# A change to a kernel

A Trainium2 kernel in raw Bass. Each change is traced through the code before it is run; then its result is given, and at the end why.

## The inputs

From the reference program:

~~~python
kernel_name = 'mk_gps_d2_gnn_r8_c6ac77'
~~~

The reference program's inputs, by name, type and shape:

~~~text
x: float32 [1250, 1024]
src: int32 [20000]
dst: int32 [20000]
edge_weight: float32 [20000]
L0_gnn_qmask: float32 [50, 60, 2]
L0_gnn_W1: float32 [1024, 512]
L0_gnn_b1: float32 [512]
L0_gnn_gate_w: float32 [4, 1024, 1]
L0_gnn_gate_b: float32 [4, 1]
L0_mix_Wq: float32 [1024, 1024]
L0_mix_bq: float32 [1024]
L0_mix_Wk: float32 [1024, 1024]
L0_mix_bk: float32 [1024]
L0_mix_Wv: float32 [1024, 1024]
L0_mix_bv: float32 [1024]
L0_mix_Wo: float32 [1024, 1024]
L0_mix_bo: float32 [1024]
L0_ffn_gate: float32 [1024, 8]
L0_ffn_experts_w1: float32 [8, 1024, 512]
L0_ffn_experts_w2: float32 [8, 512, 1024]
L0_ffn_experts_w3: float32 [8, 1024, 512]
L1_gnn_bias: float32 [1024]
L1_mix_q_w: float32 [1024, 1024]
L1_mix_q_b: float32 [1024]
L1_mix_k_w: float32 [1024, 1024]
L1_mix_k_b: float32 [1024]
L1_mix_v_w: float32 [1024, 1024]
L1_mix_v_b: float32 [1024]
L1_mix_o_w: float32 [1024, 1024]
L1_mix_o_b: float32 [1024]
L1_ffn_w_gate: int32 [384, 1024]
L1_ffn_w_up: int32 [384, 1024]
L1_ffn_w_down: int32 [1024, 384]
~~~

## The kernel

This version passes the check below. Parts that the changes do not touch are left out, as marked.

~~~python
from contextlib import contextmanager, ExitStack
import math
import numpy as np
import concourse.bass as bass
from concourse import mybir
F32, F32R, I32, U32, U16, BF16 = (mybir.dt.float32, mybir.dt.float32r, mybir.dt.int32, mybir.dt.uint32,
                                  mybir.dt.uint16, mybir.dt.bfloat16)
ALU = mybir.AluOpType
ACT = mybir.ActivationFunctionType
AX = mybir.AxisListType
P = 128
N = 1250
# ... lines 13 to 58 left out
class Phase:
    spent = []
    def __init__(self, nc, tag, wall=True):
        self.nc, self.tag, self.wall, self.ctx, self.sems = nc, tag, wall, ExitStack(), []
    def __enter__(self):
        return self
    def __exit__(self, *a):
        self.ctx.close()
        if a[0] is None:
            self.spent += self.sems
            if self.wall:
                self.nc.all_engine_barrier()
                self.nc.clear_and_free_semaphores(self.spent)
                self.nc.all_engine_barrier()
                self.spent.clear()
    def sem(self, n):
        self.sems.append(self.nc.alloc_semaphore(f"{self.tag}_{n}"))
        return self.sems[-1]
    def raises(self, n, order, each=1):
        return Signal(self.sem(n), order, each)
    def hand_on(self, *signals):
        self.sems = [t for t in self.sems if t not in [g.sem for g in signals]]
        return signals
    def take(self, *signals):
        self.sems += [g.sem for g in signals]
        return signals
    def sb(self, n, shape, d=F32):
        return self.ctx.enter_context(self.nc.sbuf_tensor(f"{self.tag}_{n}", shape, d))
    def banks(self, count):
        return [self.ctx.enter_context(self.nc.psum_tensor(f"{self.tag}_bank{i}", [P, 512], F32))
                for i in range(count)]
    def block(self):
        return Stream(self.nc)
    def branches(self):
        return self.ctx.enter_context(self.nc.Block())
# ... lines 94 to 234 left out
def sort_and_embed(nc, xh, xl, x_dram, w_dram, bias_dram, x1, res, dram, idx, pay, spill, raw, then, xa, kept, ps, room, place, lent, xb):
# ... lines 236 to 243 left out
    with Phase(nc, "em") as p:
# ... lines 245 to 301 left out
        py, pg = [ps[:, 4 + b] for b in range(2)], two_banks(ps, 6)
# ... lines 303 to 678 left out
def project(nc, tag, at, xh, xl, w_dram, base, out, raw, first, more, at_stored, base_stored, then, then_scale, xr, kept, ps, ar):
    SLOTS, MADE, BEGUN = 4, 4, 4
    with Phase(nc, tag) as p:
# ... lines 682 to 698 left out
        py = [two_banks(ps, 4 + 2 * b) for b in range(2)]
# ... lines 700 to 828 left out
def project_and_count(nc, tag, at, w_dram, bias_dram, res, dram, c16, first, more, at_stored, xr, halves, ps, ox, ar0):
    SLOTS, MADE, HB, HOT, PAIR = 4, 4, TC // 2, 3, 2
    UN = HB * HOME
    with Phase(nc, tag) as p:
# ... lines 833 to 862 left out
        py = [two_banks(ps, b) for b in (2, 0)]
# ... lines 864 to 1094 left out
def graph_overflow(nc, dram, c16, spill):
# ... lines 1096 to 1098 left out
    with Phase(nc, "gb") as p:
# ... lines 1100 to 1210 left out
def attention(nc, tag, xh, xl, at, w_dram, bq_dram, bkv_dram, softly, raw, first, then, xr, xr_free, kept, ps, begun, place, onto, beside=None, taken=(), room=None):
# ... lines 1212 to 1215 left out
    with Phase(nc, tag) as p:
# ... lines 1217 to 1708 left out
def graph_layer(nc, tag, g, cnt, dram, zero, seats, res, res_stored, rows, xn, gate_dram, gate, logits, given):
# ... lines 1710 to 1713 left out
    with Phase(nc, tag) as p:
# ... lines 1715 to 2097 left out
def route(nc, tag, g, res, gate, logits, seats, seat, answer, share, plan, rows, early, x_in, w_dram, exraw, given, blank):
    with Phase(nc, tag) as p:
# ... lines 2100 to 2106 left out
        scored, read = p.raises("scored", C[M:]), p.raises("read", PAIRS)
# ... lines 2108 to 2118 left out
        io, step, before, tri, ones, ident = (given[n_] for n_ in ("io", "step", "before", "tri", "ones", "ident"))
# ... lines 2120 to 2254 left out
                e.wait_ge(*ranked[q])
                e.tensor_tensor(place[:, pair], table[:, pair], first[:].unsqueeze(1).broadcast_to([TP, 2, EX]), ALU.add)
                d()
                for k in range(TOP):
                    e.tensor_tensor(picked[:, k, pair], hot[:, k, pair], place[:, pair], ALU.mult)
                d()
                e.tensor_reduce(seatf[:, :, pair], picked[:, :, pair], AX.X, ALU.add)
                d()
                e.tensor_copy(seat[0:TP, :, pair], seatf[:, :, pair]).then_inc(seated.sem)
            moments_of(5)
            moments_of(6)
            e.tensor_scalar(first[:], io[:], float(SEATS), None, ALU.mult)
            scale(5)
            scale(6)
            choose(0)
            moments_of(7)
            scale(7)
            give(0)
            choose(1)
            moments_of(8)
            scale(8)
            give(1)
            choose(2)
            moments_of(9)
            give(2)
            scale(9)
            choose(3)
            give(3)
            choose(4)
            give(4)
            e.tensor_tensor(df[:], top[:, :, 1], top[:, :, 0], ALU.subtract).then_inc(gap.sem)
            e.wait_ge(*totals["all"])
            e.tensor_copy(tiles[:], pt[0:TP, 0:EX])
            d()
            e.tensor_scalar(whole[:], tiles[:], float(P - 1), None, ALU.add)
            d()
            e.tensor_scalar(whole[:], whole[:], 7, None, ALU.arith_shift_right)
            d()
            e.tensor_copy(tiles[:], whole[:])
            d()
            e.tensor_tensor_scan(upto[:], tiles[:], tiles[:], 0.0, ALU.add, ALU.max)
            e.tensor_scalar(slack[:], tiles[:], -float(P), float(SEATS), ALU.mult, ALU.add)
            d()
            e.tensor_tensor(shift[:], upto[:], tiles[:], ALU.subtract)
            d()
            e.scalar_tensor_tensor(shift[:], shift[:], float(P), first[:], ALU.mult, ALU.subtract)
            d()
            e.tensor_tensor(place[:], place[:], shift[:].unsqueeze(1).broadcast_to([TP, TC, EX]), ALU.add)
            d()
            for k in range(TOP):
                e.tensor_tensor(picked[:, k], hot[:, k], place[:], ALU.mult)
            d()
            e.tensor_reduce(seatf[:], picked[:], AX.X, ALU.add)
            d()
            e.tensor_copy(answer[0:TP], seatf[:])
            tall = lambda t: t.unsqueeze(1).broadcast_to([TP, NTILE, EX])
            e.tensor_tensor(past[:], tall(upto[:]), step[:].unsqueeze(2).broadcast_to([TP, NTILE, EX]), ALU.is_le)
            d()
            e.tensor_tensor(jump[:], past[:], tall(slack[:]), ALU.mult)
            e.tensor_reduce(owner[:], past[:], AX.X, ALU.add)
            d()
            e.tensor_reduce(start[:], jump[:], AX.X, ALU.add)
            e.tensor_scalar(owner[:], owner[:], float(EX - 1), None, ALU.min)
            d()
            e.scalar_tensor_tensor(start[:], step[:], float(P), start[:], ALU.mult, ALU.add)
            d()
            e.tensor_copy(change[:, 0:1], owner[:, 0:1])
            e.tensor_tensor(change[:, 1:NTILE], owner[:, 1:NTILE], owner[:, 0:NTILE - 1], ALU.subtract)
            d()
            e.tensor_copy(plan[:, 0], start[0:1])
            e.tensor_scalar(plan[:, 1], owner[0:1], float(UNITS), None, ALU.mult)
            e.tensor_copy(plan[:, 2], change[0:1])
            e.wait_ge(*raised["raised"])
            e.tensor_scalar(sums[:], ex[:], 1.0, None, ALU.add)
            d()
            e.reciprocal(share[:, 0], sums[:])
            d()
            e.tensor_tensor(share[:, 1], share[:, 0], ex[:], ALU.mult)
        p.hand_on(*x_out, units_in)
    return x_out, units_in
def experts(nc, tag, seats, served, w_dram, plan, raw, units_in, xr, xr_free, raw_, then):
    RING = 6
    STEPS = range(NTILE + 1)
    with Phase(nc, tag) as p:
        T = range(NTILE)
        UP, DOWN = range(KC), range(KC, UNITS)
        line = [(i, u) for s in STEPS for i, part in ((s, UP), (s - 1, DOWN)) for u in part if 0 <= i < NTILE]
        turn = {unit: n for n, unit in enumerate(line)}
        loaded = [p.raises(f"loaded{u}", T, 16) for u in range(UNITS)]
        high = p.raises("high", line)
        low = p.raises("low", line)
        spent = p.raises("spent", line)
        p.take(units_in)
        ahead = Ahead(p, raw_, range(4))
        x_in = [p.raises(f"x_in{b}", range(b, NTILE, 2), 16) for b in range(2)]
        y_out = [p.raises(f"y_out{b}", range(b, NTILE, 2), 16) for b in range(2)]
        consts = p.raises("consts", ["one", "ident"])
        x_turned, x_high, x_low = (p.raises(n, T) for n in ("x_turned", "x_high", "x_low"))
        silu, hidden, h_turned, h_high, h_low = (p.raises(n, T) for n in ("silu", "hidden", "h_turned", "h_high", "h_low"))
        served_ = p.raises("served", T)
        wh, wl = p.sb("wh", [P, RING, D], F32R), p.sb("wl", [P, RING, D], F32R)
        xh, xl = p.sb("xh", [P, 2, KC, P], F32R), p.sb("xl", [P, 2, KC, P], F32R)
        sg, hf = p.sb("sg", [P, HID]), p.sb("hf", [P, HID])
        hh, hl = p.sb("hh", [P, HC, P], F32R), p.sb("hl", [P, HC, P], F32R)
        y = [xr[:, 2], p.sb("y", [P, D])[:]]
        ident = p.sb("ident", [P, P])
        pg, pu, ph = (p.ctx.enter_context(nc.psum_tensor(f"{tag}_{n}", [P, HID], F32)) for n in ("pg", "pu", "ph"))
        px = p.ctx.enter_context(nc.psum_tensor(f"{tag}_px", [P, KC, P], F32))
        py = p.ctx.enter_context(nc.psum_tensor(f"{tag}_py", [P, 2, HID], F32))
        block = p.block()
        def row(e, i):
            return e.value_load(plan[0:1, 0, i:i + 1], min_val=0, max_val=EX * SEATS + (SPARE - 1) * P)
        @block.sync
        def _(e):
            units, news = {}, {}
            def load_x(i):
                start = row(e, i)
                if i >= 2:
                    e.wait_ge(*x_turned[i - 2])
                e.dma_start(xr[:, i % 2], seats[bass.ds(start, P)]).then_inc(x_in[i % 2].sem, 16)
            def store_y(i):
                e.wait_ge(*served_[i])
                e.dma_start(served[i * P:(i + 1) * P], y[i % 2]).then_inc(y_out[i % 2].sem, 16)
            def load(i, u):
                if i:
                    e.wait_ge(*low[i - 1, u])
                e.dma_start(raw[u], w_dram[bass.ds(units[i] + u, 1)].rearrange("a p n -> p (a n)"),
                            **(dict(cond=news[i] > 0) if i or u < FIRST else {})).then_inc(loaded[u].sem, 16)
            for t in xr_free:
                e.wait_ge(*t.last())
            load_x(0)
            for s in range(NTILE + 2):
                if s < NTILE:
                    units[s] = e.value_load(plan[0:1, 1, s:s + 1], min_val=0, max_val=(EX - 1) * UNITS)
                    news[s] = e.value_load(plan[0:1, 2, s:s + 1], min_val=0, max_val=EX - 1)
                    if s == 0:
                        e.wait_ge(*units_in[FIRST - 1])
                    for u in UP[0:4]:
                        load(s, u)
                    if s + 1 < NTILE:
                        load_x(s + 1)
                    for u in UP[4:]:
                        load(s, u)
                if 1 <= s <= NTILE:
                    for u in DOWN:
                        load(s - 1, u)
                if s >= 2:
                    store_y(s - 2)
                if s == NTILE // 2:
                    for t in range(4):
                        ahead.load(e, then, t)
            e.wait_ge(*y_out[1].last())
        def make_low(e, unit):
            n = turn[unit]
            e.wait_ge(*high[unit])
            return e.tensor_tensor(wl[:, n % RING], raw[unit[1]], wh[:, n % RING].bitcast(F32), ALU.subtract)
        @block.gpsimd
        def _(e):
            identity(e, ident, consts)
        @block.tensor
        def _(e):
            e.wait_ge(*consts["ident"])
            def turn_x(i):
                e.wait_ge(*x_in[i % 2][i])
                if i:
                    e.wait_ge(*x_low[i - 1])
                for k in range(KC):
# ... lines 2422 to 2448 left out
                        turn_x(s + 1)
                    for k in UP[4:]:
                        up(s, k)
                if s:
                    e.wait_ge(*h_low[s - 1])
                    if s >= 2:
                        e.wait_ge(*served_[s - 2])
                    for u in DOWN:
                        down(s - 1, u)
                if s < NTILE:
                    e.wait_ge(*hidden[s])
                    for k in range(HC):
                        m = e.transpose(ph[:, k * P:(k + 1) * P], hf[:, k * P:(k + 1) * P], ident[:])
                    m.then_inc(h_turned.sem)
        @block.scalar
        def _(e):
            def make_high(unit):
                n = turn[unit]
                e.wait_ge(*loaded[unit[1]][unit[0]])
                if n >= RING:
                    e.wait_ge(*spent[line[n - RING]])
                e.activation(wh[:, n % RING], raw[unit[1]], ACT.Copy).then_inc(high.sem)
            def split_x(i):
                e.wait_ge(*x_turned[i])
                if i >= 2:
                    e.wait_ge(*spent[i - 2, KC - 1])
                e.activation(xh[:, i % 2], px[:], ACT.Copy).then_inc(x_high.sem)
            ahead = RING - 1
            for n in range(ahead):
                make_high(line[n])
                if n == 2:
                    split_x(0)
            for n, (i, u) in enumerate(line):
                if n + ahead < len(line):
                    make_high(line[n + ahead])
                if u == 3 and i + 1 < NTILE:
                    split_x(i + 1)
                if u == KC - 1:
                    e.wait_ge(*spent[i, u])
                    if i:
                        e.wait_ge(*hidden[i - 1])
                    e.activation(sg[:], pg[:], ACT.Silu).then_inc(silu.sem)
                    if i == 0:
                        e.wait_ge(*h_turned[i])
                        e.activation(flat(hh[:]), ph[:], ACT.Copy).then_inc(h_high.sem)
                if u == UNITS - 1:
                    if i >= 2:
                        e.wait_ge(*y_out[i % 2][i - 2])
                    e.wait_ge(*spent[i, u])
                    e.activation(y[i % 2], flat(py[:]), ACT.Copy).then_inc(served_.sem)
                    if i + 1 < NTILE:
                        e.wait_ge(*h_turned[i + 1])
                        e.activation(flat(hh[:]), ph[:], ACT.Copy).then_inc(h_high.sem)
        @block.vector
        def _(e):
            def split_x(i):
                e.wait_ge(*x_high[i])
                e.tensor_tensor(xl[:, i % 2], px[:], xh[:, i % 2].bitcast(F32), ALU.subtract).then_inc(x_low.sem)
            def split_h(i):
                e.wait_ge(*h_high[i])
                e.tensor_tensor(flat(hl[:]), ph[:], flat(hh[:]).bitcast(F32), ALU.subtract).then_inc(h_low.sem)
            ahead = RING - 1
            for n in range(ahead):
                make_low(e, line[n]).then_inc(low.sem)
                if n == 2:
                    split_x(0)
            for n, (i, u) in enumerate(line):
                if n + ahead < len(line):
                    make_low(e, line[n + ahead]).then_inc(low.sem)
                if u == 3 and i + 1 < NTILE:
                    split_x(i + 1)
                if u == KC - 1:
                    e.wait_ge(*silu[i])
                    if i:
                        e.wait_ge(*h_turned[i - 1])
                    e.tensor_tensor(hf[:], sg[:], pu[:], ALU.mult).then_inc(hidden.sem)
                    if i == 0:
                        split_h(i)
                if u == UNITS - 1 and i + 1 < NTILE:
                    split_h(i + 1)
        p.hand_on(*ahead.loaded, y_out[0])
    return ahead, y_out[0]
def serve(nc, tag, xh, xl, served, answer, share, w_dram, bias_dram, bias2_dram, res, raw, first, res_stored, then, xr, served_last, kept, ps, place):
    with Phase(nc, tag) as p:
        C, U = range(TC), range(KC)
        HALVES = [slice(0, D // 2), slice(D // 2, D)]
        n = Norm(p, rows=node_rows)
        got = [[p.raises(f"got{k}{b}", range(b, TC, 2), 16) for b in range(2)] for k in range(TOP)]
        x_in = [p.raises(f"x_in{b}", range(b, TC, 3), 32) for b in range(3)]
        x_out = [p.raises(f"x_out{b}", range(b, TC, 3), 32) for b in range(3)]
        ld, consts = p.raises("ld", ["bias", "bias2"], 16), p.raises("consts", ["one", "ident"])
        mixed = p.raises("mixed", C)
        normed, turned, high, low = (p.raises(n_, C) for n_ in ("normed", "turned", "high", "low"))
        done, summed, added = (p.raises(n_, C) for n_ in ("done", "summed", "added"))
        SLOTS = 4
        p.take(*first.loaded, *res_stored, served_last)
        w = Resident(p, KC, D, first.raw, SLOTS, first, kept, lent=[place])
        ahead, query = Ahead(p, raw, [2, 0, 1, 3]), Query(raw, place)
        spent, q_high, q_low, begun = (p.raises(n_, ["q"]) for n_ in ("spent", "q_high", "q_low", "begun"))
        warm = p.sb("warm", [P, 1])
        y = p.sb("y", [P, TOP, 2, D])
        xn = p.sb("xn", [P, 2, D])
        bias, bias2 = p.sb("bias", [P, D]), xn[:, 1]
        ident = p.sb("ident", [P, P])
        px = [two_banks(ps, 2 * b).rearrange("p (k n) -> p k n", n=P) for b in range(2)]
        py = [two_banks(ps, 4 + 2 * b) for b in range(2)]
        block = p.block()
        @block.sync
        def _(e):
            def load(c):
                if c >= 3:
                    e.wait_ge(*x_out[c % 3][c - 3])
                move(e, xr[:, c % 3], res[nodes(c)], x_in[c % 3].sem)
            for t in res_stored:
                e.wait_ge(*t.last())
            load(0)
            for u in range(SLOTS, SLOTS + 2):
                w.load(e, w_dram, u)
            load(1)
            for u in range(SLOTS + 2, KC):
                w.load(e, w_dram, u)
            e.wait_ge(*served_last.last())
            load(2)
            e.dma_start(bias[:], bias_dram.broadcast_to([P, D])).then_inc(ld.sem, 16)
            e.dma_start(bias2, bias2_dram.broadcast_to([P, D])).then_inc(ld.sem, 16)
            e.wait_ge(*w.low[KC - 1])
            for s in range(4):
                ahead.load(e, then, s)
            for c in C:
                e.wait_ge(*added[c])
                move(e, res[nodes(c)], xr[:, c % 3], x_out[c % 3].sem)
                if c + 3 < TC:
                    load(c + 3)
        @block.gpsimd
        def _(e):
            def gather(c):
                b = c % 2
                if c >= 2:
                    e.wait_ge(*mixed[c - 2])
                for k in range(TOP):
                    e.indirect_dma_start(y[:, k, b], None, served, bass.IndirectOffsetOnAxis(
                        answer[:, k, c:c + 1].bitcast(U32), 0)).then_inc(got[k][b].sem, 16)
            identity(e, ident, consts)
            e.wait_ge(*served_last.last())
            gather(0)
            for c in C[1:]:
                gather(c)
        @block.tensor
        def _(e):
            def turn(c):
                r, b = TP, c % 2
                e.wait_ge(*normed[c])
                if c >= 2:
                    e.wait_ge(*low[c - 2])
                for k in U:
                    m = e.transpose(px[b][:, k, 0:r], xn[0:r, b, k * P:(k + 1) * P], ident[0:r, 0:r])
                m.then_inc(turned.sem)
            e.wait_ge(*consts["ident"])
            turn(0)
            for c in C:
                r, b = TP, c % 2
                e.wait_ge(*low[c])
                if c >= 2:
                    e.wait_ge(*summed[c - 2])
                order = U if c < TC - 1 else [SLOTS, *(k for k in U if k != SLOTS)]
                for k in order:
                    if k == KC - 2 and 0 < c < TC - 1:
# ... lines 2616 to 2704 left out
def gated_mlp(nc, tag, xh, xl, up_dram, down_dram, hc, dtype, scale, res, out, raw, first, res_stored, xr, kept, ps, begun):
# ... lines 2706 to 2708 left out
    with Phase(nc, tag) as p:
# ... lines 2710 to 2958 left out
~~~

## The check

Each version is built for the chip and then run in the instruction-level simulator with its race detector on. The run must end, and the outputs must be finite and agree with the reference within bounds. A version can fail by a data race, a semaphore race, a deadlock, NaN or inf, wrong values, a read of memory that it has not written, or a refusal by the build. The simulator fills memory that was never written with NaN and refuses most reads of bytes that still belong to an earlier tile. The race detector takes semaphore waits and drains, with what follows from them, as order. Queue order serves between TensorE's matmuls and transposes, except in the row-tile case below; on another engine it does not order a compute instruction's write after an earlier compute instruction's read, whatever the distance. It also counts as data races, when nothing orders them, two engines on one PSUM bank and 32-partition quadrant, reads included; two matmuls from different row tiles of one tiling mode into one bank and quadrant; and two Pool instructions in which different Q7 cores both read or both write the same 16 partitions, the cores being counted from each operand's start partition. A wait on an engine's compute instruction covers its earlier compute instructions. Most reads of SBUF or PSUM bytes last written under another tensor's name are refused, padding included.

## Change 1, to the kernel above

~~~diff
--- before.py
+++ after.py
@@ -2529,7 +2529,7 @@
         p.hand_on(*ahead.loaded, y_out[0])
     return ahead, y_out[0]
 def serve(nc, tag, xh, xl, served, answer, share, w_dram, bias_dram, bias2_dram, res, raw, first, res_stored, then, xr, served_last, kept, ps, place):
-    with Phase(nc, tag) as p:
+    with Phase(nc, tag, wall=False) as p:
         C, U = range(TC), range(KC)
         HALVES = [slice(0, D // 2), slice(D // 2, D)]
         n = Norm(p, rows=node_rows)
~~~

### Trace

1. The diff has one hunk. It changes `with Phase(nc, tag) as p:` in `serve` to `with Phase(nc, tag, wall=False) as p:`. No access inside `serve` changes. Only `Phase.__exit__` behaves differently. It concerns all of `serve`'s scoped SBUF (`warm`, `y`, `xn`, `bias`, `ident`, and what `Resident` and `Norm` hold), the shared PSUM `ps`, and every semaphore not handed on.

2. The exit path. `self.ctx.close()` runs in both versions and gives the SBUF addresses back to the allocator. `self.spent += self.sems` also runs in both. Under `if self.wall:` stand `all_engine_barrier()`, `clear_and_free_semaphores(self.spent)`, a second `all_engine_barrier()`, and `self.spent.clear()`. All four now drop out for `serve`.

3. Are `serve`'s semaphores lost or cleared wrongly? `spent = []` is a class list, and `+=` extends it in place and binds the same object to the instance. The next walled phase therefore clears `serve`'s semaphores together with its own, between two barriers. Their names carry `tag`, so they stay distinct while alive. Since they are not freed, the next phase gets other numbers, so no stale count can meet its waits. This closes for C.

4. Do they run out? The printed `serve` raises 4 `got`, 3 `x_in`, 3 `x_out`, `ld`, `consts`, `mixed`, four of the `normed` group, three of the `done` group and four of the `spent` group. That is 24, plus taken ones and those of `Norm`, `Resident` and `Ahead`. The Trainium skill's overview gives 256 per NeuronCore. The next phase's total is not printed, but experts' printed list of roughly forty suggests room. No refusal is shown.

5. Deadlock? Removing barriers adds no wait, and the in-order streams of each engine keep their order. Each wait in `serve` still has its producer. This closes.

6. Which engine leaves `serve` early? The gpsimd stream is `identity(e, ident, consts)`, `e.wait_ge(*served_last.last())`, `gather(0)`, then `for c in C[1:]: gather(c)`. Every gather from c = 2 waits `mixed[c - 2]`. With N = 1250 over rows of TP, and `moments_of(9)` in `route` as the last chunk, TC = 10. The last gather, c = 9, waits only for `mixed[7]`. After issuing it, Pool has nothing more to do in the printed stream.

7. What remains then? Gather 9 must land in `y[:, k, 1]`, chunk 7 must still be normalised into `xn[:, 1]`, and chunks 8 and 9 must be mixed and normalised into `xn[:, 0]` and `xn[:, 1]`. TensorE must run `e.transpose(px[b][:, k, 0:r], xn[0:r, b, ...], ident[0:r, 0:r])` for all three, which reads `ident` eight times each. The projection into `py` and the additions follow, using `bias`. None of this is waited for by Pool.

8. Does that matter to the next phase? Every other phase header printed opens SBUF through the same `p.sb`, that is `nc.sbuf_tensor` entered on its own stack. After `ctx.close()`, the next phase is given the addresses of `y` (2·2·1024·4 = 16 KiB per partition, D = 1024 from `two_banks` and KC), `xn` (8 KiB), `bias`, `ident` and the resident weights. Pool's usual first work, as in `serve` and `experts`, is `identity(e, ident, consts)` with no wait in front. It would write bytes that TensorE, VectorE or a gather of `serve` still uses.

9. The sync queue as a second source. Its last printed work is `e.wait_ge(*added[c])` then the store for c = 9. So SP does wait for the last addition, and its later loads follow most of `serve`. Whether `added[9]` covers all readers of every buffer depends on lines left out. Pool, and TensorE after its last matmul, have no such wait.

10. PSUM. `ps` is shared, `py` sits on banks 4–7 and `px` on 0–3. TensorE finishes chunk 9's products before VectorE or ScalarE has evacuated them. A next phase whose first TensorE write goes to those banks needs a wait that covers that evacuation, and `summed` and `added` are not visibly handed on. The PSUM rule, by bank and quadrant, makes that overlap a collision. The hand-on lines and the next phase's opening are left out, so this is a likely fault rather than a proven one.

11. Could handed-on signals replace the wall? They are there for the results passed on: `begun`, `ahead`, `res` stores. Freed scratch such as `ident`, `y` and `xn` was guarded by the barrier, and nothing printed makes Pool wait for a signal that its last reader is done. The handed-on signals still protect data flow, so values are not the first fault.

12. Weighing. Semaphore reuse and deadlock close in steps 3 and 5. The open fault is the reuse of freed SBUF, with Pool running ahead after `mixed[7]`, and PSUM reuse behind it. The next phase's first lines are not printed, which leaves some room. The forecast is that the race detector reports unordered accesses between `serve`'s tail and the following phase's first writes.

Verdict before the run: it fails with a data race (chance of passing: 7 in 100).

### Result

The version read memory that it had not written, or went out of bounds.

~~~text
RuntimeError: Attempt to read data for sbuf tensor se_ident (id: 186) accessed memory that's potentially conflicting with
  - m1_mf (line 86, 
~~~

## Why change 1 failed

Another version passed the same check. Against the failing version:

~~~diff
--- before.py
+++ after.py
@@ -2335,7 +2335,7 @@
 def experts(nc, tag, seats, served, w_dram, plan, raw, units_in, xr, xr_free, raw_, then):
     RING = 6
     STEPS = range(NTILE + 1)
-    with Phase(nc, tag) as p:
+    with Phase(nc, tag, wall=False) as p:
         T = range(NTILE)
         UP, DOWN = range(KC), range(KC, UNITS)
         line = [(i, u) for s in STEPS for i, part in ((s, UP), (s - 1, DOWN)) for u in part if 0 <= i < NTILE]
@@ -2529,7 +2529,7 @@
         p.hand_on(*ahead.loaded, y_out[0])
     return ahead, y_out[0]
 def serve(nc, tag, xh, xl, served, answer, share, w_dram, bias_dram, bias2_dram, res, raw, first, res_stored, then, xr, served_last, kept, ps, place):
-    with Phase(nc, tag, wall=False) as p:
+    with Phase(nc, tag) as p:
         C, U = range(TC), range(KC)
         HALVES = [slice(0, D // 2), slice(D // 2, D)]
         n = Norm(p, rows=node_rows)
~~~

The message reports a read through `se_ident`, whose bytes conflict with `m1_mf`. The `se_` name fits `ident = p.sb("ident", [P, P])` in `serve`. `m1_mf` is likely scratch of a following phase. The reader is likely TensorE, in `e.transpose(px[b][:, k, 0:r], xn[0:r, b, k * P:(k + 1) * P], ident[0:r, 0:r])`. The message names neither instruction nor the writing engine.

`self.ctx.close()` frees the address of `ident` while the program is being built, so a later phase may be given it. Only the calls under `if self.wall:` made every engine finish `serve` before any engine began the next phase. With `wall=False` an engine that is done early, such as Pool after its last `gather(c)`, can go ahead. A write to `m1_mf` then precedes the remaining transposes.

The deciding rule is in the check: "Most reads of SBUF or PSUM bytes last written under another tensor's name are refused". The refusal came before any reported race.

The line `with Phase(nc, tag) as p:` in `serve` restores the barriers. The other hunk drops the wall after `experts`, before `serve` begins, and gives no order between `serve` and the phases after it. That cures the missing order rather than silencing the check, and the same barriers protected these bytes in the original kernel. On a chip (not run) harm is possible: the Trainium skill's architecture page ("The Big Picture") says engines run in parallel and unsynchronised access to the same memory is a real hazard. A transpose with overwritten `ident` gives wrong numbers.

The trace in hindsight. Steps 6 to 8 reached the mechanism, and step 7 names `ident` as still in use. Step 12 went wrong: it turned that reuse into "unordered accesses" and forecast a race. It did not test the finding against the rule that refuses most reads of bytes last written under another tensor's name. Two names on one address, with the old one still to be read, already pointed to that refusal.

Step 8 also assumed that Pool's `identity` would be the first overwrite. The message names `m1_mf`, so that writer is unconfirmed. Step 11 treated data values as safe although an overwritten `ident` feeds every transpose still to run; its claim had no printed line behind it.

Step 4's "roughly forty" for `experts` is too high: with twelve units the listed semaphores come to about thirty. This does not change its conclusion.

Step 10's PSUM fault was never reported. The passing version has the barriers after `serve` again, so that overlap cannot arise there.

To carry over. When a barrier is removed at the end of a phase whose scratch is freed, look for a late read of an old buffer that an early engine of the next phase can overwrite. If old and new tensors have different names, weigh the stale-owner refusal before the race report.
